# Completion semaphores for the key-stack loads of the cross-attention, indexed by buffer parity and head quad

A Trainium2 kernel in raw Bass, reviewed for correctness before it was run.

## The reference

~~~python
import numpy as np
import jax
import jax.numpy as jnp
def _softmax(x, axis=-1):
    return jax.nn.softmax(x, axis=axis)
def _gelu(x):
    return jax.nn.gelu(x, approximate=True)
def _silu(x):
    return jax.nn.silu(x)
def _sigmoid(x):
    return jax.nn.sigmoid(x)
def _layernorm(x, axis=-1, eps=1e-05):
    m = jnp.mean(x, axis=axis, keepdims=True)
    v = jnp.var(x, axis=axis, keepdims=True)
    return (x - m) / jnp.sqrt(v + eps)
def _scatter_add(tgt, idx, src, axis=0):
    return tgt.at[idx].add(src)
def _segment_sum(src, seg, n):
    return jax.ops.segment_sum(src, seg, n)
kernel_name = 'mk_perceiver_d1_seqx_r8_22f2fb'
def setup_inputs(seed: int=0):
    np.random.seed(seed)
    _w = jnp.asarray
    def _rec_inputs():
        import jax
        import jax.numpy as jnp
        _rk = jax.random.key(seed)
        x = -0.0002928 + 1 * jax.random.normal(jax.random.fold_in(_rk, 1), (4, 128, 128), jnp.float32)
        _lenS = 128 - jax.random.randint(jax.random.fold_in(_rk, 7), (4,), 0, max(1, 128 // 4) + 1, jnp.int32)
        _lenS2 = 2048 - jax.random.randint(jax.random.fold_in(_rk, 8), (4,), 0, max(1, 2048 // 4) + 1, jnp.int32)
        _ctx_1024P = jax.random.normal(jax.random.fold_in(_rk, 11), (4, 16, 128), jnp.float32)
        _ctx_1024c = jax.random.dirichlet(jax.random.fold_in(_rk, 511), 0.3 * jnp.ones((16,), jnp.float32), (4, 2048))
        _ctx_1024t = jnp.einsum('bsk,bkd->bsd', _ctx_1024c, _ctx_1024P)
        _ctx_1024t = _ctx_1024t * jax.lax.rsqrt(jnp.mean(jnp.square(_ctx_1024t)) + 1e-12) * 0.953939
        ctx_1024 = -1.39393e-06 + 0.999914 * (_ctx_1024t + 0.3 * jax.random.normal(jax.random.fold_in(_rk, 611), (4, 2048, 128), jnp.float32))
        _validS = jnp.arange(128)[None, :] < _lenS[:, None]
        _validS2 = jnp.arange(2048)[None, :] < _lenS2[:, None]
        _causal = jnp.tril(jnp.ones((128, 128), dtype=bool))
        mask_Bx1xSxS2_if1 = jnp.where(jnp.ones((4, 1, 128, 2048), dtype=bool), 1, 0).astype(jnp.int32)
        return (x, ctx_1024, mask_Bx1xSxS2_if1)
    x, ctx_1024, mask_Bx1xSxS2_if1 = _rec_inputs()
    def _L0_xattn_setup():
        import jax, jax.numpy as jnp
        import numpy as np
        D_MODEL = 128
        N_HEADS = 16
        D_K = D_MODEL // N_HEADS
        B, S = (2, 256)
        key = jax.random.key(seed)
        ks = jax.random.split(key, 12)
        sc = 1.0 / np.sqrt(D_MODEL)
        inp = {'q': jax.random.normal(ks[0], (B, S, D_MODEL), jnp.float32), 'k': jax.random.normal(ks[1], (B, S, D_MODEL), jnp.float32), 'v': jax.random.normal(ks[2], (B, S, D_MODEL), jnp.float32), 'mask': jnp.ones((B, 1, S, S), jnp.int32), 'Wq': jax.random.normal(ks[3], (D_MODEL, D_MODEL), jnp.float32) * sc, 'bq': jnp.zeros((D_MODEL,), jnp.float32), 'Wk': jax.random.normal(ks[4], (D_MODEL, D_MODEL), jnp.float32) * sc, 'bk': jnp.zeros((D_MODEL,), jnp.float32), 'Wv': jax.random.normal(ks[5], (D_MODEL, D_MODEL), jnp.float32) * sc, 'bv': jnp.zeros((D_MODEL,), jnp.float32), 'Wo': jax.random.normal(ks[6], (D_MODEL, D_MODEL), jnp.float32) * sc, 'bo': jnp.zeros((D_MODEL,), jnp.float32)}
        return inp
    _L0_xattn_all = _L0_xattn_setup()
    _L0_xattn_in = {k: v for k, v in _L0_xattn_all.items() if k in ('Wq', 'bq', 'Wk', 'bk', 'Wv', 'bv', 'Wo', 'bo')}
    del _L0_xattn_all
    def _L0_attn_setup():
        import jax, jax.numpy as jnp
        import numpy as np
        DIM = 128
        B, S = (4, 512)
        key = jax.random.key(seed)
        ks = jax.random.split(key, 7)
        s = 1.0 / np.sqrt(DIM)
        return {'x': jax.random.normal(ks[0], (B, S, DIM), dtype=jnp.float32), 'wq': jax.random.uniform(ks[1], (DIM, DIM), minval=-s, maxval=s, dtype=jnp.float32), 'bq': jax.random.uniform(ks[2], (DIM,), minval=-s, maxval=s, dtype=jnp.float32), 'wk': jax.random.uniform(ks[3], (DIM, DIM), minval=-s, maxval=s, dtype=jnp.float32), 'bk': jax.random.uniform(ks[4], (DIM,), minval=-s, maxval=s, dtype=jnp.float32), 'wv': jax.random.uniform(ks[5], (DIM, DIM), minval=-s, maxval=s, dtype=jnp.float32), 'bv': jax.random.uniform(ks[6], (DIM,), minval=-s, maxval=s, dtype=jnp.float32)}
    _L0_attn_all = _L0_attn_setup()
    _L0_attn_in = {k: v for k, v in _L0_attn_all.items() if k in ('wq', 'bq', 'wk', 'bk', 'wv', 'bv')}
    del _L0_attn_all
    def _L0_ffn_setup():
        import jax, jax.numpy as jnp
        import numpy as np
        D_MODEL = 128
        EXPANSION = 4
        D_HIDDEN = D_MODEL * EXPANSION
        NUM_STAGES = int(np.log2(D_HIDDEN))
        def butterfly(y, weights, dim):
            lead = y.shape[:-1]
            for stage in range(weights.shape[0]):
                s = 2 ** stage
                nb = dim // (2 * s)
                yr = y.reshape(*lead, nb, 2, s)
                a = yr[..., 0, :]
                b = yr[..., 1, :]
                w = weights[stage].reshape(nb, s, 2, 2)
                na = w[..., 0, 0] * a + w[..., 0, 1] * b
                nb2 = w[..., 1, 0] * a + w[..., 1, 1] * b
                y = jnp.stack([na, nb2], axis=-2).reshape(*lead, dim)
            return y
        key = jax.random.key(seed)
        ks = jax.random.split(key, 6)
        B, S = (4, 256)
        x = jax.random.normal(ks[0], (B, S, D_MODEL), jnp.float32)
        W_exp = jax.random.normal(ks[1], (D_MODEL, D_HIDDEN), jnp.float32) * 0.02
        b_exp = jnp.zeros((D_HIDDEN,), jnp.float32)
        up_weights = jax.random.normal(ks[2], (NUM_STAGES, D_HIDDEN // 2, 2, 2), jnp.float32) * 0.02
        up_bias = jnp.zeros((D_HIDDEN,), jnp.float32)
        down_weights = jax.random.normal(ks[3], (NUM_STAGES, D_HIDDEN // 2, 2, 2), jnp.float32) * 0.02
        W_con = jax.random.normal(ks[4], (D_HIDDEN, D_MODEL), jnp.float32) * 0.02
        b_con = jnp.zeros((D_MODEL,), jnp.float32)
        down_bias = jnp.zeros((D_MODEL,), jnp.float32)
        return dict(x=x, W_exp=W_exp, b_exp=b_exp, up_weights=up_weights, up_bias=up_bias, down_weights=down_weights, W_con=W_con, b_con=b_con, down_bias=down_bias)
    _L0_ffn_all = _L0_ffn_setup()
    _L0_ffn_in = {k: v for k, v in _L0_ffn_all.items() if k in ('W_exp', 'b_exp', 'up_weights', 'up_bias', 'down_weights', 'W_con', 'b_con', 'down_bias')}
    del _L0_ffn_all
    return {'x': x, 'ctx_1024': ctx_1024, 'mask_Bx1xSxS2_if1': mask_Bx1xSxS2_if1, 'L0_xattn_Wq': _L0_xattn_in['Wq'], 'L0_xattn_bq': _L0_xattn_in['bq'], 'L0_xattn_Wk': _L0_xattn_in['Wk'], 'L0_xattn_bk': _L0_xattn_in['bk'], 'L0_xattn_Wv': _L0_xattn_in['Wv'], 'L0_xattn_bv': _L0_xattn_in['bv'], 'L0_xattn_Wo': _L0_xattn_in['Wo'], 'L0_xattn_bo': _L0_xattn_in['bo'], 'L0_attn_wq': _L0_attn_in['wq'], 'L0_attn_bq': _L0_attn_in['bq'], 'L0_attn_wk': _L0_attn_in['wk'], 'L0_attn_bk': _L0_attn_in['bk'], 'L0_attn_wv': _L0_attn_in['wv'], 'L0_attn_bv': _L0_attn_in['bv'], 'L0_ffn_W_exp': _L0_ffn_in['W_exp'], 'L0_ffn_b_exp': _L0_ffn_in['b_exp'], 'L0_ffn_up_weights': _L0_ffn_in['up_weights'], 'L0_ffn_up_bias': _L0_ffn_in['up_bias'], 'L0_ffn_down_weights': _L0_ffn_in['down_weights'], 'L0_ffn_W_con': _L0_ffn_in['W_con'], 'L0_ffn_b_con': _L0_ffn_in['b_con'], 'L0_ffn_down_bias': _L0_ffn_in['down_bias']}
def reference(x, ctx_1024, mask_Bx1xSxS2_if1, L0_xattn_Wq, L0_xattn_bq, L0_xattn_Wk, L0_xattn_bk, L0_xattn_Wv, L0_xattn_bv, L0_xattn_Wo, L0_xattn_bo, L0_attn_wq, L0_attn_bq, L0_attn_wk, L0_attn_bk, L0_attn_wv, L0_attn_bv, L0_ffn_W_exp, L0_ffn_b_exp, L0_ffn_up_weights, L0_ffn_up_bias, L0_ffn_down_weights, L0_ffn_W_con, L0_ffn_b_con, L0_ffn_down_bias):
    import jax
    import jax.numpy as jnp
    def _L0_xattn_ref(q, k, v, mask, Wq, bq, Wk, bk, Wv, bv, Wo, bo):
        import jax, jax.numpy as jnp
        import numpy as np
        D_MODEL = 128
        N_HEADS = 16
        D_K = D_MODEL // N_HEADS
        B, S = (2, 256)
        bs = q.shape[0]
        def proj(x, W, b):
            y = x @ W + b
            return y.reshape(bs, -1, N_HEADS, D_K).transpose(0, 2, 1, 3)
        qh, kh, vh = (proj(q, Wq, bq), proj(k, Wk, bk), proj(v, Wv, bv))
        scores = jnp.einsum('bhqd,bhkd->bhqk', qh, kh) / jnp.sqrt(jnp.float32(D_K))
        scores = jnp.where(mask == 0, jnp.float32(-1000000000.0), scores)
        attn = jax.nn.softmax(scores, axis=-1)
        out = jnp.einsum('bhqk,bhkd->bhqd', attn, vh)
        concat = out.transpose(0, 2, 1, 3).reshape(bs, -1, N_HEADS * D_K)
        return concat @ Wo + bo
    def _L0_attn_ref(x, wq, bq, wk, bk, wv, bv):
        import jax, jax.numpy as jnp
        import numpy as np
        DIM = 128
        B, S = (4, 512)
        scale = x.shape[-1] ** (-0.5)
        q = x @ wq.T + bq
        k = x @ wk.T + bk
        v = x @ wv.T + bv
        scores = jnp.einsum('bqd,bkd->bqk', q, k) * scale
        attn = jax.nn.softmax(scores, axis=-1)
        return jnp.einsum('bqk,bkd->bqd', attn, v)
    def _L0_ffn_ref(x, W_exp, b_exp, up_weights, up_bias, down_weights, W_con, b_con, down_bias):
        import jax, jax.numpy as jnp
        import numpy as np
        D_MODEL = 128
        EXPANSION = 4
        D_HIDDEN = D_MODEL * EXPANSION
        NUM_STAGES = int(np.log2(D_HIDDEN))
        def butterfly(y, weights, dim):
            lead = y.shape[:-1]
            for stage in range(weights.shape[0]):
                s = 2 ** stage
                nb = dim // (2 * s)
                yr = y.reshape(*lead, nb, 2, s)
                a = yr[..., 0, :]
                b = yr[..., 1, :]
                w = weights[stage].reshape(nb, s, 2, 2)
                na = w[..., 0, 0] * a + w[..., 0, 1] * b
                nb2 = w[..., 1, 0] * a + w[..., 1, 1] * b
                y = jnp.stack([na, nb2], axis=-2).reshape(*lead, dim)
            return y
        h = jnp.einsum('bsd,dh->bsh', x, W_exp) + b_exp
        h = butterfly(h, up_weights, D_HIDDEN)
        h = jax.nn.gelu(h + up_bias, approximate=False)
        h = butterfly(h, down_weights, D_HIDDEN)
        y = jnp.einsum('bsh,hd->bsd', h, W_con) + b_con
        return y + down_bias
    x = x + _L0_xattn_ref(_layernorm(x, axis=-1), ctx_1024, ctx_1024, mask_Bx1xSxS2_if1, L0_xattn_Wq, L0_xattn_bq, L0_xattn_Wk, L0_xattn_bk, L0_xattn_Wv, L0_xattn_bv, L0_xattn_Wo, L0_xattn_bo)
    x = x + _L0_attn_ref(_layernorm(x, axis=-1), L0_attn_wq, L0_attn_bq, L0_attn_wk, L0_attn_bk, L0_attn_wv, L0_attn_bv)
    x = x + _L0_ffn_ref(_layernorm(x, axis=-1), L0_ffn_W_exp, L0_ffn_b_exp, L0_ffn_up_weights, L0_ffn_up_bias, L0_ffn_down_weights, L0_ffn_W_con, L0_ffn_b_con, L0_ffn_down_bias)
    return x
_drawn_inputs = setup_inputs
def setup_inputs(seed=0):
    import zlib
    import numpy as np
    out = dict(_drawn_inputs(seed))
    spreads = {'L0_xattn_bq': (0.0, 0.333),
     'L0_xattn_bk': (0.0, 0.8),
     'L0_xattn_bv': (0.0, 0.1),
     'L0_xattn_bo': (0.0, 0.1),
     'L0_ffn_b_exp': (0.0, 0.1),
     'L0_ffn_up_bias': (0.0, 0.1),
     'L0_ffn_b_con': (0.0, 0.1),
     'L0_ffn_down_bias': (0.0, 0.1)}
    factors = {'L0_attn_wq': 3.154, 'L0_attn_bq': 8.0, 'L0_attn_wk': 3.066, 'L0_attn_bk': 8.0}
    for name, (base, spread) in spreads.items():
        noise = np.random.default_rng([zlib.crc32(name.encode()), seed]).standard_normal(out[name].shape)
        drawn = base * np.exp(spread * noise) if base else spread * noise
        out[name] = jnp.asarray(drawn.astype(out[name].dtype))
    for name, factor in factors.items():
        out[name] = (out[name] * factor).astype(out[name].dtype)
    return out
~~~

## The kernel before

This version failed with a semaphore race:

~~~text
SemaphoreRace: SP (I-171) increments semaphore 130:k_in2 from 96 to 112 and is not ordered after PE (I-3163)'s wait for it >= 96, which can be met by SP (I-102) (incremented it to 16), SP (I-103) (incremented it to 32), SP (I-104) (incremented it to 48), SP (I-105) (incremented it to 64), SP (I-106) (incremented it to 80), SP (I-107) (incremented it to 96) and also by SP (I-103) (incremented it to 32), SP (I-104) (incremented it to 48), SP (I-105) (incremented it to 64), SP (I-106) (incremented it to 80), SP (I-107) (incremented it to 96) and this update: on hardware the wait may pass after either.
~~~

Parts that the change does not touch are left out, as marked.

~~~python
from contextlib import ExitStack
import concourse.bass as bass
from concourse import mybir
F32 = mybir.dt.float32
BF16 = mybir.dt.bfloat16
I32 = mybir.dt.int32
ALU = mybir.AluOpType
ACT = mybir.ActivationFunctionType
AX = mybir.AxisListType
EPS = 1e-5
ROW = (0, 8, 16, 24, 35, 43)
MAX_ROW = 32
ROWS = 51
K_PART = (0, 1, 2, 0, 0, 1)
Q_PART = (0, 0, 0, 2, 1, 1)
K_LOADS = ((0, 24, 3), (24, 8, 1), (35, 16, 2))
Q_LOADS = ((0, 32, 0), (35, 16, 4))
def perceiver_block(nc, x, ctxT_in, mask, w_q, w_k, w_v, w_o, a_wqT, a_wkT, a_wvT, w_exp, b_exp, w_up, w_block, w_row,
                    up_bias, w_down, w_conT, bias_cols, bias_rows, out, q_scratch, k_scratch, q_full, row_scratch):
    B, S, D = x.shape
    KEYS = ctxT_in.shape[2]
    H, DK = 16, 8
    KT = KEYS // 128
    PAIRS = H // 2
    QUADS = H // 4
    G = B * QUADS
    CHUNKS = KEYS // 512
    WAVES = G * CHUNKS
    HID = w_exp.shape[1]
    HB = HID // 128
    STAGES = w_up.shape[0]
    MROWS = 3
    assert S == 128 and D == 128 and CHUNKS == 4 and HB == 4
    with ExitStack() as es:
        def sb(name, shape, dt=F32):
            return es.enter_context(nc.sbuf_tensor(name, shape, dt))
        def psum(name, shape):
            return es.enter_context(nc.psum_tensor(name, shape, F32))
        def sem(name):
            return es.enter_context(nc.semaphore(name))
# ... lines 41 to 82 left out
        t_xnT = sb("t_xnT", [128, S])
        s_qT = sb("s_qT", [128, S])
        s_kT = sb("s_kT", [128, S])
        s_v = sb("s_v", [128, D])
        s_negmax = sb("s_negmax", [128, 1])
        s_sum = sb("s_sum", [128, 1])
        s_rsum = sb("s_rsum", [128, 1])
        s_p = sb("s_p", [128, S])
        s_pT = sb("s_pT", [128, S])
        x2 = sb("x2", [128, B, D])
        x2b = sb("x2b", [128, B, D])
        f_xnT = sb("f_xnT", [128, B * S])
        f_h = probs[:, 0, :, :, :].rearrange("p e h c -> p (e h) c")
        stage_w = sb("stage_w", [128, 2, 2 * HID])
        up_y = sb("up_y", [128, 2, HID])
        down_y = sb("down_y", [128, 2, HID])
        BLOCK = 32
        BLOCKS, INNER = HID // BLOCK, BLOCK.bit_length() - 1
        block_y = sb("block_y", [BLOCKS, 2, BLOCK])
        block_w = sb("block_w", [BLOCKS, INNER, 2 * BLOCK])
        row_y = sb("row_y", [BLOCK, 2, BLOCKS])
        row_w = sb("row_w", [BLOCK, STAGES - INNER, 2 * BLOCKS])
        bf_a, bf_b = qf, qrest
        up_bcol = sb("up_bcol", [128, HB])
        ub_col = sb("ub_col", [128, HB])
        w_dn = xnT[:].rearrange("p (j d) -> p j d", j=HB)
        y_sb = xn
        mask_min = sb("mask_min", [128, B])
        mask_low = sb("mask_low", [128, 1])
        flag_f = sb("flag_f", [1, 1])
        flag = sb("flag", [1, 1], I32)
        mask_sb = kstack[:, 0, :, :].rearrange("p a k -> p (a k)").bitcast(I32).rearrange("p (b k) -> p b k", b=B)
        g_mem = kstack[:].rearrange("p a b k -> p (a b k)").bitcast(F32)
        g_kT, g_keep, g_drop, g_s, g_pT, g_v, g_mask = (g_mem[:, KEYS * i:KEYS * i + KEYS] for i in range(7))
        g_q, g_qh, g_heads, g_negmax, g_sum = (g_mem[:, a:b] for a, b in (
            (14336, 14848), (14848, 14976), (14976, 14992), (14992, 14993), (14993, 14994)))
        ps_a = psum("ps_a", [128, 2, 512])
        ps_c = psum("ps_c", [128, 2, 2, 512])
        ps_o = psum("ps_o", [128, 512])
        ps_m = psum("ps_m", [128, 512])
        in_x, in_x1, in_wq, in_wk, in_wv, in_rows, in_tail = map(sem, ("in_x", "in_x1", "in_wq", "in_wk", "in_wv", "in_rows", "in_tail"))
        in_ctx = [sem(f"in_ctx{c}") for c in range(CHUNKS)]
        in_ffn, in_row, row_out = sem("in_ffn"), sem("in_row"), sem("row_out")
        in_stage = [sem("in_stage0"), sem("in_stage1")]
        q_out = [sem("q_out0"), sem("q_out1")]
        q_in = [sem("q_in0"), sem("q_in1")]
        k_out_first = [sem("k_out_first0"), sem("k_out_first1")]
        k_out = [sem(f"k_out{b}") for b in range(B)]
        k_in_first = [sem("k_in_first0"), sem("k_in_first1")]
        k_in = [sem(f"k_in{z}") for z in range(QUADS)]
        fill_in = sem("fill_in")
        y_out = sem("y_out")
        dve = sem("dve_chain")
        pool = sem("pool_chain")
        act = sem("act_chain")
        stage_done = sem("stage_done")
        consts = sem("consts")
        var_ready, rstd_ready, xn_ready, xnT_ps, xnT_ready, q_ps, qf_ready, q_split = map(
            sem, ("var_ready", "rstd_ready", "xn_ready", "xnT_ps", "xnT_ready", "q_ps", "qf_ready", "q_split"))
        k_ps, k1_ready, krest_ready, k2_ready, k3_ready, v_ps, v_ready, vt_ones = map(
            sem, ("k_ps", "k1_ready", "krest_ready", "k2_ready", "k3_ready", "v_ps", "v_ready", "vt_ones"))
        a_ps, a_max, pv_done = map(sem, ("a_ps", "a_max", "pv_done"))
        b_ps = [sem("b_ps0"), sem("b_ps1")]
        p_ready = [sem("p_ready0"), sem("p_ready1")]
        negmax_ready, mparts_ready, m_ps, m_ready = map(sem, ("negmax_ready", "mparts_ready", "m_ps", "m_ready"))
        oT_ready, o_ps, osum_ready, att_ready = map(sem, ("oT_ready", "o_ps", "osum_ready", "att_ready"))
        tail_ps, tail_sb, t_var, t_rs, x1v_ready, xo_ready, t_xn_ready, s_max_ready = map(
            sem, ("tail_ps", "tail_sb", "t_var", "t_rs", "x1v_ready", "xo_ready", "t_xn_ready", "s_max_ready"))
        up_b_ready, down_ready, out_bias_ready, up_ps, gelu_ready, dn_tps, w_dn_ready, dn_ps, y_ready = map(
            sem, ("up_b_ready", "down_ready", "out_bias_ready", "up_ps", "gelu_ready", "dn_tps", "w_dn_ready", "dn_ps", "y_ready"))
        mask_in = sem("mask_in")
        mask_read, low_ready, low_ps, low_read, flag_ready = map(
            sem, ("mask_read", "low_ready", "low_ps", "low_read", "flag_ready"))
        q_saved, g_in_q, g_in_mask, g_mask_read, g_k_ready, g_qh_ready, g_s_ps, g_max_ready, g_p_ready = map(
            sem, ("q_saved", "g_in_q", "g_in_mask", "g_mask_read", "g_k_ready", "g_qh_ready", "g_s_ps", "g_max_ready", "g_p_ready"))
        g_pT_ps, g_pT_ready, g_o_ps, g_o_read, g_dve = map(
            sem, ("g_pT_ps", "g_pT_ready", "g_o_ps", "g_o_read", "g_dve"))
        def chain_of(eng, s):
            n = [0]
            def link(ins, wait=True):
                n[0] += 1
                ins.then_inc(s, 1)
                if wait:
                    eng.wait_ge(s, n[0])
            return link
        LEAD = 6
        TAIL = ["turn_att", "project", "turn_x1", "qkv", "scores", "turn_p", "self_out", "turn_x2"]
        TAIL_AT = dict(zip(((2, 1), (3, 1), (6, 1), (7, 1), (8, 1), (10, 1), (11, 1), (14, 1)), TAIL))
        PREP_AT = {(0, 0): ("k", 0), (1, 1): ("k", 1), (4, 0): ("k", 2), (5, 1): ("k", 3),
                   (8, 0): ("v", 0), (9, 1): ("v", 1), (12, 0): ("v", 2), (13, 1): ("v", 3)}
        def shared_task(n, place):
            b, at = divmod(n, CHUNKS * QUADS)
            g, c = divmod(n, CHUNKS)
            if (c, place) == (1, 0) and g >= 1:
                return "out", g - 1, "out", 0
            if (c, place) == (3, 0) and g + 1 < G:
                return "max", g + 1, "max", 0
            if (n, place) == (WAVES - 1, 1):
                return "ffn", 0, "down", 0
            if 1 <= b and b + 1 < B and (at, place) in PREP_AT:
                return ("prep", b + 1) + PREP_AT[at, place]
            if b >= 1 and (at, place) in TAIL_AT:
                return "tail", b - 1, TAIL_AT[at, place], 0
            return None
        def freed_by(task):
            kind, b, what, c = task
            if kind == "out":
                return osum_ready, b + 1
            if kind == "max":
                return m_ready, 2 * (b + 1)
            if kind == "ffn":
                return w_dn_ready, 1
            if kind == "prep" and what == "v":
                return v_ready, CHUNKS * b + c + 1
            if kind == "prep":
                return (g_k_ready, CHUNKS * (b - B) + c + 1) if b >= B else (krest_ready, CHUNKS * b + c + 1)
            return tail_sb, len(TAIL) * b + TAIL.index(what) + 1
        K_BANK = (ps_c[:, 0, 0, :], ps_c[:, 0, 1, :], ps_c[:, 1, 0, :], ps_c[:, 1, 1, :])
        V_BANK = (ps_a[:, 0, :], ps_a[:, 1, :], ps_o[:], ps_m[:])
        K1_BANK = (ps_a[:, 0, :], ps_a[:, 1, :], ps_o[:], ps_m[:])
        V1_BANK = (ps_a[:, 0, :], ps_a[:, 1, :], ps_o[:], ps_m[:])
        order = ([("max", 0, "max", 0)] + [shared_task(n, place) for n in range(WAVES) for place in range(2)]
                 + [("out", G - 1, "out", 0)] + [("tail", B - 1, what, 0) for what in TAIL])
        order = [t for t in order if t]
        before = {order[0]: (v_ready, 2 * CHUNKS)}
        for task, earlier in zip(order[1:], order):
            before[task] = freed_by(earlier)
        G_PREP = [("k", c) for c in range(CHUNKS)] + [("v", c) for c in range(CHUNKS)]
        general = [t for b in range(B, 2 * B) for t in [("prep", b) + p for p in G_PREP] + [("tail", b, what, 0) for what in TAIL]]
        before[general[0]] = (y_ready, B)
        for task, earlier in zip(general[1:], general):
            before[task] = freed_by(earlier)
        PHASES = ((0, 1), (1, B))
        WARM, KEEP = 16, 8
        UP_BANK = (ps_c[:, 0, 0, :], ps_c[:, 0, 1, :], ps_c[:, 1, 0, :], ps_c[:, 1, 1, :])
        DOWN_BANK = (ps_a[:, 0, :], ps_a[:, 1, :], ps_o[:], ps_m[:])
        FFN_PHASES = ((0, B - 1), (B - 1, B))
        def g_bank(c):
            return ps_c[:, c // 2, c % 2, :]
        PIECES = [("blocks", 0)] + [("stage", n) for n in range(STAGES)] + [("row", 0)] + [("stage", n) for n in range(STAGES, 2 * STAGES)]
        QUOTA = (2, 2, 2, 2, 1, 1, 1, 2, 1, 1, 1, 2, 1, 2, 1, 2)
        pieces_of, at_piece = [], 0
        for quota in QUOTA:
            pieces_of.append(PIECES[at_piece:at_piece + quota])
            at_piece += quota
        pieces_of[-1] = pieces_of[-1] + PIECES[at_piece:]
        def masked(eng):
            eng.wait_ge(flag_ready, 1)
            return eng.If(eng.value_load(flag[:], min_val=0, max_val=1) == 1)
        block = es.enter_context(nc.Block())
        def put_k(eng, b, c0, c1, done):
            eng.wait_ge(k3_ready, CHUNKS * b + c1)
            eng.dma_start(k_scratch[b % 2, :, :, 512 * c0:512 * c1].rearrange("i f k -> f i k"),
                          kparts[:, :, 512 * c0:512 * c1]).then_inc(done, 16)
        def get_k(eng, b, z, c0, c1, done):
            for row, n, parts in K_LOADS:
                for h in range(2):
                    src = k_scratch[b % 2, 0:parts, :, 512 * c0:512 * c1].rearrange("i (d z e h) k -> (i d) z e h k", d=DK, z=QUADS, e=2)
                    eng.dma_start(kstack[64 * h + row:64 * h + row + n, b % 2, 2 * z:2 * z + 2, 512 * c0:512 * c1],
                                  src[:, z, :, h, :]).then_inc(done, 16)
        def put_q(eng, i):
            b0, b1 = PHASES[i]
            sl = slice(S * b0, S * b1)
            eng.wait_ge(q_split, 3 * i + 3)
            for s0, parts in ((0, (0, 1)), (3, (2, 3)), (4, (1, 2))):
                n = 3 if s0 == 0 else 1 if s0 == 3 else 2
                eng.dma_start(q_scratch[s0:s0 + n, :, sl].rearrange("s f c -> f s c"),
                              qparts[:, parts[0]:parts[1], sl].broadcast_to([128, n, S * (b1 - b0)])).then_inc(q_out[i], 16)
        def get_q(eng, i):
            b0, b1 = PHASES[i]
            sl = slice(S * b0, S * b1)
            eng.wait_ge(q_out[i], 48)
            for row, n, s0 in Q_LOADS:
                for h in range(2):
                    src = q_scratch[s0:s0 + n // DK, :, sl].rearrange("s (d p h) c -> (s d) p h c", d=DK, h=2)
                    eng.dma_start(qstack[64 * h + row:64 * h + row + n, :, sl], src[:, :, h, :]).then_inc(q_in[i], 16)
        @block.sync
        def _(sp):
            def load_ctx(b, c):
                if b >= 1:
                    sp.wait_ge(v_ps, CHUNKS * (b - 1) + c + 1)
                    sp.wait_ge(k_ps, CHUNKS * (b - 1) + c + 1)
                sp.dma_start(ctxT[:, 512 * c:512 * c + 512], ctxT_in[b % B, :, 512 * c:512 * c + 512]).then_inc(in_ctx[c], 16)
            def load_stage(n):
                src = w_up[n] if n < STAGES else w_down[2 * STAGES - 1 - n]
                if n >= 2:
                    sp.wait_ge(stage_done, n - 1)
                sp.dma_start(stage_w[:, n % 2, :], src.partition_broadcast(128)).then_inc(in_stage[n % 2], 16)
            sp.dma_start(x_sb[:, 0, :], x[0]).then_inc(in_x, 16)
            sp.dma_start(wq_sb[:], w_q).then_inc(in_wq, 16)
            for c in range(1, CHUNKS):
                load_ctx(0, c)
            sp.dma_start(wv_sb[:], w_v).then_inc(in_wv, 16)
            sp.dma_start(x_sb[:, 1:B, :], x[1:B].rearrange("b s d -> s b d")).then_inc(in_x1, 16)
            sp.wait_ge(consts, 4)
            for h in range(2):
                sp.dma_start(kstack[64 * h + MAX_ROW:64 * h + MAX_ROW + MROWS, :, :, :].rearrange("m a p k -> m (a p k)").bitcast(F32)
                             .rearrange("m (n c) -> m n c", c=256),
                             fill[:, 0:1, :].broadcast_to([MROWS, PAIRS * KEYS // 256, 256])).then_inc(fill_in, 16)
                sp.dma_start(qstack[64 * h + MAX_ROW:64 * h + MAX_ROW + MROWS, :, :].rearrange("m p c -> m (p c)").bitcast(F32)
                             .rearrange("m (n c) -> m n c", c=256),
                             fill[:, 1:2, :].broadcast_to([MROWS, PAIRS * B * S // 512, 256])).then_inc(fill_in, 16)
            put_q(sp, 0)
            put_k(sp, 0, 0, 2, k_out_first[0])
            sp.wait_ge(k_out_first[0], 16)
            get_k(sp, 0, 0, 0, 2, k_in_first[0])
            sp.wait_ge(k_out_first[1], 16)
            get_k(sp, 0, 0, 2, 4, k_in_first[1])
            for c in range(CHUNKS):
                load_ctx(1, c)
            for z in range(1, QUADS):
                get_k(sp, 0, z, 0, CHUNKS, k_in[z])
            put_q(sp, 1)
            sp.wait_ge(qf_ready, 2)
            sp.dma_start(q_full, qf[:]).then_inc(q_saved, 16)
            sp.dma_start(block_y[:, 0, :], b_exp.rearrange("o (p c) -> (o p) c", p=BLOCKS)).then_inc(in_ffn, 16)
            sp.dma_start(block_w[:], w_block).then_inc(in_ffn, 16)
            sp.dma_start(up_y[:, 0, :], w_exp).then_inc(in_ffn, 16)
            load_stage(0)
            load_stage(1)
            sp.dma_start(rows[:].rearrange("p r d -> p (r d)"), bias_rows.partition_broadcast(128)).then_inc(in_rows, 16)
            sp.dma_start(down_y[:, STAGES % 2, :], w_conT).then_inc(in_ffn, 16)
            sp.dma_start(row_w[:], w_row).then_inc(in_ffn, 16)
            sp.dma_start(ub_col[:], up_bias).then_inc(in_ffn, 16)
            get_q(sp, 1)
            for dst, src in ((wo_sb, w_o), (aq_sb, a_wqT), (ak_sb, a_wkT), (av_sb, a_wvT)):
                sp.dma_start(dst[:], src).then_inc(in_tail, 16)
            for c in range(CHUNKS):
                put_k(sp, 1, c, c + 1, k_out[1])
            for c in range(CHUNKS):
                load_ctx(2, c)
            sp.wait_ge(k_out[1], 16 * CHUNKS)
            for z in range(QUADS):
                get_k(sp, 1, z, 0, CHUNKS, k_in[z])
            for g in range(G):
                b, z = divmod(g, QUADS)
                if 1 <= b < B - 1:
                    if z == 0:
                        for other in range(QUADS):
                            sp.wait_ge(k_in[other], 96 * (b + (other > 0)))
                    if z < 2:
                        put_k(sp, b + 1, 2 * z, 2 * z + 1, k_out[b + 1])
                        put_k(sp, b + 1, 2 * z + 1, 2 * z + 2, k_out[b + 1])
                for what, n in pieces_of[g]:
                    if what == "row":
                        continue
                    if what == "blocks":
                        sp.wait_ge(row_out, 16)
                        sp.dma_start(row_y[:, 0, :], row_scratch.rearrange("o (p c) -> c (o p)", c=BLOCK),
                                     allow_slow_non_contiguous=True).then_inc(in_row, 16)
                    elif n + 2 < 2 * STAGES:
                        load_stage(n + 2)
                if 1 <= b < B - 1:
                    if z == 1:
                        sp.wait_ge(k_out[b + 1], 16 * CHUNKS)
                        for h in range(2):
                            sp.wait_ge(b_ps[h], 2 * CHUNKS * QUADS * b)
                        for other in range(QUADS):
                            get_k(sp, b + 1, other, 0, CHUNKS, k_in[other])
                    if z >= 2 and b + 2 < B:
                        load_ctx(b + 2, 2 * z - 4)
                        load_ctx(b + 2, 2 * z - 3)
                if g == G - QUADS:
                    for h in range(2):
                        sp.wait_ge(b_ps[h], 2 * CHUNKS * QUADS * (B - 1))
                    for m in range(B):
                        sp.dma_start(mask_sb[:, m, :], mask[m, 0]).then_inc(mask_in, 16)
            def store(turn):
                for b in range(B):
                    sp.wait_ge(y_ready, B * turn + b + 1)
                    sp.dma_start(out[b], y_sb[:, b, :]).then_inc(y_out, 16)
                sp.wait_ge(y_out, 16 * B * (turn + 1))
            store(0)
            with masked(sp):
                sp.dma_start(g_q, q_full).then_inc(g_in_q, 16)
                for b in range(B):
                    for c in range(CHUNKS):
                        load_ctx(B + b, c)
                    if b >= 1:
                        sp.wait_ge(g_mask_read, b)
                    sp.dma_start(g_mask.bitcast(I32), mask[b, 0]).then_inc(g_in_mask, 16)
                store(1)
        @block.gpsimd
        def _(gp):
            link = chain_of(gp, pool)
            link(nc.gpsimd.memset(ident[:], 0.0))
            link(nc.gpsimd.affine_select(out=ident[:], in_=ident[:], compare_op=ALU.not_equal, fill=1.0, base=0,
                                         pattern=[[-1, 128]], channel_multiplier=1))
            nc.gpsimd.tensor_copy(identb[:], ident[:]).then_inc(consts, 1)
            nc.gpsimd.memset(neg_half[:], -0.5).then_inc(consts, 1)
            nc.gpsimd.memset(fill[:, 0, :], 1.0019378662109375).then_inc(consts, 1)
            nc.gpsimd.memset(fill[:, 1, :], 0.0).then_inc(consts, 1)
            nc.gpsimd.memset(mparts[:], 0.0).then_inc(consts, 1)
            def split_second(b, c):
                n = CHUNKS * b + c
                gp.wait_ge(krest_ready, n + 1)
                sl = slice(512 * c, 512 * c + 512)
                nc.gpsimd.tensor_copy(kparts[:, 1, sl], krest[:, c % 2, :]).then_inc(k2_ready, 1)
            def split_third(b, c):
                n = CHUNKS * b + c
                gp.wait_ge(k2_ready, n + 1)
                sl = slice(512 * c, 512 * c + 512)
                nc.gpsimd.tensor_tensor(kparts[:, 2, sl], krest[:, c % 2, :], kparts[:, 1, sl],
                                        ALU.subtract).then_inc(k3_ready, 1)
            def split_max(g):
                i = g % 2
                gp.wait_ge(negmax_ready, g + 1)
                if g >= 2:
# ... lines 391 to 405 left out
            def butterfly(s, by_row, y, turn, weights, done=None):
# ... lines 407 to 410 left out
                first, second = (yr[:, :, e:e + 1, :].broadcast_to(shape) for e in range(2))
                w0, w1 = (weights[:, :, :, e, :] if by_row else weights[:, :, e, :, :] for e in range(2))
                a, b = bf_a[0:parts, 0:size], bf_b[0:parts, 0:size]
                va, vb = (t.rearrange("p (n i s) -> p n i s", i=2, s=s) for t in (a, b))
# ... lines 415 to 417 left out
                if done is None:
                    link(added)
                else:
                    added.then_inc(done, 1)
            def piece(what, n):
# ... lines 423 to 429 left out
                elif what == "row":
# ... lines 431 to 437 left out
                    nc.gpsimd.tensor_tensor(up_bcol[:], up_bcol[:], ub_col[:], ALU.add).then_inc(up_b_ready, 1)
                else:
                    gp.wait_ge(in_stage[n % 2], 16 * (n // 2 + 1))
                    if n >= 1:
                        gp.wait_ge(stage_done, n)
                    up = n < STAGES
                    butterfly(2 ** (n if up else 2 * STAGES - 1 - n), up, up_y if up else down_y, n, stage_w[:, n % 2, :], stage_done)
            gp.wait_ge(consts, 2)
            for i, (b0, b1) in enumerate(PHASES):
# ... lines 447 to 461 left out
            for g in range(G):
                b, z = divmod(g, QUADS)
                thirds = 1 <= b < B - 1 and z < 2
                if b >= 1 and z == 1:
# ... lines 466 to 494 left out
        def _(act_e):
            link = chain_of(act_e, act)
            def take(task, src):
# ... lines 498 to 500 left out
                if what == "max":
                    act_e.wait_ge(m_ps, b + 1)
                    g_b, z = divmod(b, QUADS)
                    for h in range(2):
                        at = 64 * h + MAX_ROW
# ... lines 506 to 513 left out
                elif what == "k":
# ... lines 515 to 517 left out
                    elif b == 1:
                        for s in k_out_first:
                            act_e.wait_ge(s, 16)
                    else:
                        act_e.wait_ge(k_out[b - 1], 16 * CHUNKS)
                    nc.scalar.activation(kparts[:, 0, sl], src, ACT.Identity, bias=cols[:, 1:2]).then_inc(k1_ready, 1)
                elif what == "v":
                    act_e.wait_ge(v_ps, n + 1)
                    if b >= 2:
                        act_e.wait_ge(pv_done, CHUNKS * QUADS * (b - 1))
                    nc.scalar.copy(vt[:, b % 2, 4 * c:4 * c + 4, :, 0:DK],
                                   src.rearrange("p (t h d) -> p t h d", t=4, h=H)).then_inc(v_ready, 1)
                elif kind == "tail":
                    if what in ("project", "self_out"):
                        return
                    act_e.wait_ge(tail_ps, len(TAIL) * b + TAIL.index(what) + 1)
                    if what == "turn_att":
# ... lines 535 to 583 left out
            for n in range(WAVES):
# ... lines 585 to 587 left out
                exp_half(n, 0, 1)
                done = shared_task(n - 1, 1) if n else None
                if done and done[2] not in ("scores", "down"):
                    take(done, ps_m[:])
# ... lines 592 to 635 left out
        def _(ve):
# ... lines 637 to 658 left out
            def take_sums(g):
                ve.wait_ge(o_ps, g + 1)
                b, z = divmod(g, QUADS)
                src = ps_m[:, 0:128].rearrange("q (j d) -> q j d", j=4)[:, :, 0:DK + 1]
                nc.vector.tensor_copy(osum[:, b % 2, 4 * z:4 * z + 4, :], src).then_inc(osum_ready, 1)
            def normalise(b):
                if b < B:
                    ve.wait_ge(osum_ready, QUADS * (b + 1))
                if b >= 1:
                    ve.wait_ge(tail_ps, len(TAIL) * (b - 1) + 1)
# ... lines 669 to 673 left out
            def take(task, src):
                kind, b, what, c = task
                if what == "k" and b < B:
                    split_rest(b, c, src)
                    return
                if kind != "tail" or what not in ("project", "scores", "self_out"):
                    return
                if what == "self_out":
                    ve.wait_ge(tail_sb, len(TAIL) * b + TAIL.index("scores") + 1)
# ... lines 683 to 704 left out
            def tail_norm(b, second):
                ve.wait_ge(t_rs, 2 * b + second + 1)
                nc.vector.tensor_scalar(t_xn[:], x2[:, b % B, :] if second else x1[:], t_mom[:, 0:1], t_rstd[:],
                                        ALU.subtract, ALU.mult).then_inc(t_xn_ready, 1)
            def search_mask(b):
# ... lines 710 to 766 left out
            for n in range(WAVES):
                g, c = divmod(n, CHUNKS)
                b, z = divmod(g, QUADS)
                ahead = n + LEAD < WAVES
                done, now = (shared_task(n - 1, 1) if n else None), shared_task(n, 0)
                if ahead:
                    wave_max(n + LEAD, 0)
# ... lines 774 to 777 left out
                if now and now[0] == "out":
                    take_sums(now[1])
                    if now[1] % QUADS == QUADS - 1:
                        normalise(now[1] // QUADS)
                if ahead:
                    wave_max(n + LEAD, 1)
# ... lines 784 to 812 left out
            with masked(ve):
# ... lines 814 to 816 left out
                for b in range(B):
# ... lines 818 to 821 left out
                    LINKS = 2 * CHUNKS
# ... lines 823 to 844 left out
        def _(pe):
# ... lines 846 to 860 left out
                    ins.then_inc(dn_tps, 1)
                elif what == "k":
                    pe.wait_ge(in_ctx[c], 16 * (b + 1))
                    pe.wait_ge(in_wk, 32)
                    nc.tensor.matmul(dst, wk_sb[:], ctxT[:, 512 * c:512 * c + 512], start=True, stop=True).then_inc(k_ps, 1)
                elif what == "v":
                    pe.wait_ge(in_ctx[c], 16 * (b + 1))
                    pe.wait_ge(in_wv, 16)
                    for t in range(4):
                        key = 512 * c + 128 * t
                        ins = nc.tensor.matmul(dst[:, 128 * t:128 * t + 128], ctxT[:, key:key + 128], wv_sb[:],
                                               start=True, stop=True)
                    ins.then_inc(v_ps, 1)
                elif what == "turn_att":
                    pe.wait_ge(att_ready, b + 1)
                    nc.tensor.transpose(dst[:, 0:S], att[:], ident[:]).then_inc(tail_ps, 1)
                elif what == "project":
                    pe.wait_ge(in_tail, 64)
                    nc.tensor.matmul(dst[:, 0:D], attT[:], wo_sb[:], start=True, stop=True).then_inc(tail_ps, 1)
                elif what in ("turn_x1", "turn_x2"):
                    pe.wait_ge(t_xn_ready, 2 * b + 1 + (what == "turn_x2"))
                    nc.tensor.transpose(dst[:, 0:S], t_xn[:], ident[:]).then_inc(tail_ps, 1)
                elif what == "qkv":
                    nc.tensor.matmul(dst[:, 0:S], aq_sb[:], t_xnT[:], start=True, stop=True)
                    nc.tensor.matmul(dst[:, S:2 * S], ak_sb[:], t_xnT[:], start=True, stop=True)
                    nc.tensor.matmul(dst[:, 2 * S:2 * S + D], t_xnT[:], av_sb[:], start=True, stop=True).then_inc(tail_ps, 1)
                elif what == "scores":
                    nc.tensor.matmul(dst[:, 0:S], s_qT[:], s_kT[:], start=True, stop=True).then_inc(tail_ps, 1)
                elif what == "turn_p":
                    nc.tensor.transpose(dst[:, 0:S], s_p[:], ident[:]).then_inc(tail_ps, 1)
                elif what == "self_out":
                    nc.tensor.matmul(dst[:, 0:D], s_pT[:], s_v[:], start=True, stop=True).then_inc(tail_ps, 1)
            def put_shared(task):
                pe.wait_ge(*before[task])
                if task[0] == "tail" and task[2] != TAIL[0]:
                    pe.wait_ge(tail_sb, len(TAIL) * task[1] + TAIL.index(task[2]))
                put(task, ps_m[:])
            def by_query(m, e, h):
                g, c = divmod(m, CHUNKS)
                b, z = divmod(g, QUADS)
                p = 2 * z + e
                if (e, h) == (0, 0):
                    if g == 0:
                        if c == 0:
                            pe.wait_ge(q_in[0], 64)
                            pe.wait_ge(fill_in, 64)
                        if c % 2 == 0:
                            pe.wait_ge(k_in_first[c // 2], 96)
                    elif c == 0:
                        pe.wait_ge(k_in[z], 96 * (b + (z > 0)))
                        if (b, z) == (1, 0):
                            pe.wait_ge(q_in[1], 64)
                if m >= 1 and h == 0:
                    pe.wait_ge(a_max, 2 * (m - 1) + e + 1)
                at = slice(64 * h, 64 * h + ROWS)
                nc.tensor.matmul(ps_c[:, e, h, :], qstack[at, p, S * b:S * b + S],
                                 kstack[at, b % 2, p, 512 * c:512 * c + 512], start=True, stop=True).then_inc(a_ps, 1)
            def by_key(n, e, h):
                g, c = divmod(n, CHUNKS)
                b, z = divmod(g, QUADS)
                p = 2 * z + e
                if c == 0:
                    pe.wait_ge(m_ready, 2 * (g + 1))
                if 2 * n + e >= 1:
                    pe.wait_ge(p_ready[h], 2 * n + e)
                at = slice(64 * h, 64 * h + ROWS)
                for t in range(4):
                    key = 512 * c + 128 * t
                    ins = nc.tensor.matmul(ps_a[:, h, 128 * t:128 * t + 128], kstack[at, b % 2, p, key:key + 128],
                                           qstack[at, p, S * b:S * b + S], start=True, stop=True)
                ins.then_inc(b_ps[h], 1)
            def outputs(n):
                g, c = divmod(n, CHUNKS)
                b, z = divmod(g, QUADS)
                for h in range(2):
                    pe.wait_ge(p_ready[h], 2 * n + 2)
                if c == 0:
                    if z == 0:
                        pe.wait_ge(v_ready, CHUNKS * (b + 1))
                    if g >= 1:
                        pe.wait_ge(oT_ready, g)
                for t in range(4):
                    for e in range(2):
                        for h in range(2):
                            j = 2 * e + h
                            ins = nc.tensor.matmul(ps_o[32 * j:32 * j + DK + 1, 0:S], vt[:, b % 2, 4 * c + t, 4 * z + j, :],
                                                   probs[:, n % 2, e, h, 128 * t:128 * t + 128],
                                                   start=(c == 0 and t == 0), stop=(c == CHUNKS - 1 and t == 3))
                ins.then_inc(pv_done, 1)
            def turn_xn(i):
                for b in range(*PHASES[i]):
                    pe.wait_ge(xn_ready, b + 1)
                    ins = nc.tensor.transpose(ps_o[:, S * b:S * b + S], xn[:, b, :], ident[:])
                ins.then_inc(xnT_ps, 1)
            def project_q(i):
                sl = slice(S * PHASES[i][0], S * PHASES[i][1])
                pe.wait_ge(xnT_ready, i + 1)
                nc.tensor.matmul(ps_m[:, sl], wq_sb[:], xnT[:, sl], start=True, stop=True).then_inc(q_ps, 1)
            def keep_clock(n, dst):
# ... lines 960 to 1070 left out
def kernel(**inputs):
# ... lines 1072 to 1074 left out
    def arr(name):
        return np.asarray(inputs[name])
    def flat(a):
        return a.reshape(1, -1)
    heads, dk = 16, 8
    perm = np.arange(heads * dk).reshape(heads, dk).T.reshape(-1)
# ... lines 1081 to 1104 left out
    aps = [nc.dram_tensor(f"in_{n}", a.shape, mybir.dt.from_np(a.dtype), kind="ExternalInput").ap() for n, a in arrays.items()]
    shape = arrays["x"].shape
    keys = arrays["ctxT"].shape[2]
    out = nc.dram_tensor("out_x", shape, F32, kind="ExternalOutput").ap()
    q_scratch = nc.dram_tensor("q_scratch", (6, 128, shape[0] * shape[1]), BF16).ap()
    k_scratch = nc.dram_tensor("k_scratch", (2, 3, 128, keys), BF16).ap()
    q_full = nc.dram_tensor("q_full", (128, shape[0] * shape[1]), F32).ap()
    row_scratch = nc.dram_tensor("row_scratch", arrays["b_exp"].shape, F32).ap()
    perceiver_block(nc, *aps, out, q_scratch, k_scratch, q_full, row_scratch)
    got = run_bass_kernel_spmd(nc, [{f"in_{n}": a for n, a in arrays.items()}], core_ids=[0])
    return got.results[0]["out_x"]
~~~

## The change

The key stack and its DRAM scratch each hold two batches, so loads for one batch are issued while the previous batch is still being used. Each load group except those of batch 0's quad 0 now signals a semaphore chosen by batch parity and head quad, so loads of neighbouring batches never count on the same semaphore. A helper, `k_loaded`, gives the semaphore and count that mean a batch's quad has arrived. TensorE uses it before reading the stack, and the sync queue uses it before overwriting the scratch.

~~~diff
--- before.py
+++ after.py
@@ -128,9 +128,9 @@
         q_in = [sem("q_in0"), sem("q_in1")]
         k_out_first = [sem("k_out_first0"), sem("k_out_first1")]
         k_out = [sem(f"k_out{b}") for b in range(B)]
         k_in_first = [sem("k_in_first0"), sem("k_in_first1")]
-        k_in = [sem(f"k_in{z}") for z in range(QUADS)]
+        k_in = [[sem(f"k_in{i}{z}") for z in range(QUADS)] for i in range(2)]
         fill_in = sem("fill_in")
         y_out = sem("y_out")
         dve = sem("dve_chain")
         pool = sem("pool_chain")
@@ -211,8 +211,10 @@
         general = [t for b in range(B, 2 * B) for t in [("prep", b) + p for p in G_PREP] + [("tail", b, what, 0) for what in TAIL]]
         before[general[0]] = (y_ready, B)
         for task, earlier in zip(general[1:], general):
             before[task] = freed_by(earlier)
+        def k_loaded(b, z):
+            return k_in[b % 2][z], 96 * (b // 2 + ((b % 2, z) != (0, 0)))
         PHASES = ((0, 1), (1, B))
         WARM, KEEP = 16, 8
         UP_BANK = (ps_c[:, 0, 0, :], ps_c[:, 0, 1, :], ps_c[:, 1, 0, :], ps_c[:, 1, 1, :])
         DOWN_BANK = (ps_a[:, 0, :], ps_a[:, 1, :], ps_o[:], ps_m[:])
@@ -290,9 +292,9 @@
             get_k(sp, 0, 0, 2, 4, k_in_first[1])
             for c in range(CHUNKS):
                 load_ctx(1, c)
             for z in range(1, QUADS):
-                get_k(sp, 0, z, 0, CHUNKS, k_in[z])
+                get_k(sp, 0, z, 0, CHUNKS, k_in[0][z])
             put_q(sp, 1)
             sp.wait_ge(qf_ready, 2)
             sp.dma_start(q_full, qf[:]).then_inc(q_saved, 16)
             sp.dma_start(block_y[:, 0, :], b_exp.rearrange("o (p c) -> (o p) c", p=BLOCKS)).then_inc(in_ffn, 16)
@@ -312,15 +314,15 @@
             for c in range(CHUNKS):
                 load_ctx(2, c)
             sp.wait_ge(k_out[1], 16 * CHUNKS)
             for z in range(QUADS):
-                get_k(sp, 1, z, 0, CHUNKS, k_in[z])
+                get_k(sp, 1, z, 0, CHUNKS, k_in[1][z])
             for g in range(G):
                 b, z = divmod(g, QUADS)
                 if 1 <= b < B - 1:
                     if z == 0:
                         for other in range(QUADS):
-                            sp.wait_ge(k_in[other], 96 * (b + (other > 0)))
+                            sp.wait_ge(*k_loaded(b - 1, other) if (b, other) != (1, 0) else (k_in_first[1], 96))
                     if z < 2:
                         put_k(sp, b + 1, 2 * z, 2 * z + 1, k_out[b + 1])
                         put_k(sp, b + 1, 2 * z + 1, 2 * z + 2, k_out[b + 1])
                 for what, n in pieces_of[g]:
@@ -337,9 +339,9 @@
                         sp.wait_ge(k_out[b + 1], 16 * CHUNKS)
                         for h in range(2):
                             sp.wait_ge(b_ps[h], 2 * CHUNKS * QUADS * b)
                         for other in range(QUADS):
-                            get_k(sp, b + 1, other, 0, CHUNKS, k_in[other])
+                            get_k(sp, b + 1, other, 0, CHUNKS, k_in[(b + 1) % 2][other])
                     if z >= 2 and b + 2 < B:
                         load_ctx(b + 2, 2 * z - 4)
                         load_ctx(b + 2, 2 * z - 3)
                 if g == G - QUADS:
@@ -906,9 +908,9 @@
                             pe.wait_ge(fill_in, 64)
                         if c % 2 == 0:
                             pe.wait_ge(k_in_first[c // 2], 96)
                     elif c == 0:
-                        pe.wait_ge(k_in[z], 96 * (b + (z > 0)))
+                        pe.wait_ge(*k_loaded(b, z))
                         if (b, z) == (1, 0):
                             pe.wait_ge(q_in[1], 64)
                 if m >= 1 and h == 0:
                     pe.wait_ge(a_max, 2 * (m - 1) + e + 1)
~~~

## The check

The check is the build for the chip, then a run in the instruction-level simulator with its race detector on. The run must end, and the outputs must be finite and agree with the reference within bounds. The ways it can end:

A. it passes
B. a data race: two accesses to the same memory (SBUF, PSUM or DRAM) that nothing orders, a PSUM bank conflict among them
C. a semaphore race: a wait that different increments can meet, or an increment or clear that is not ordered with a wait and can change what the wait sees
D. deadlock or hang: instructions wait on each other for ever, whether the build finds the cycle, the simulator stops, or the run times out
E. NaN or inf turns up in an output or on the way
F. wrong values: finite, but they differ from the reference by more than the check allows
G. a read of memory that was never written or still holds another tile's data, or an access out of bounds
H. the build refuses the kernel: no space, an operand or instruction that the hardware rules do not allow, or a check of the builder such as low-precision accumulation
I. the chip stops the program with an error

## The review, before the run

**Counts, k_in (highest risk).** One `get_k` issues three loads for each of two halves, so it adds 6 × 16 = 96.
- `k_in[0][0]` is raised only by batch 2, because batch 0 quad 0 uses `k_in_first`. `k_loaded(2, 0)` gives 96·(1+0) = 96, which is correct.
- `k_in[0][1..3]` are raised by batches 0 and 2. The waits are 96·(0+1) = 96 and 96·(1+1) = 192.
- `k_in[1][0..3]` are raised by batches 1 and 3. The waits are 96 and 192.

Every wait equals the full sum of the loads issued to that point, so no wait asks for too much or too little.

**The old race.** Batch 1's loads no longer touch the semaphores on which TensorE waits for batch 0. The next increments of `k_in[0][z]` are batch 2's, issued at g = 5. They follow `sp.wait_ge(b_ps[h], 2 * CHUNKS * QUADS * b)`, which is 32 for both h. `b_ps` reaches 32 only when all 16 waves of `by_key` for batch 0 are done. On TensorE each batch-0 `by_query`, with its wait for 96, comes before that.

For `k_in[1][z]`, batch 3's loads come at g = 9 after `b_ps` ≥ 64, which lies after every batch-1 wait. The sync queue's own waits at g = 4 and g = 8 precede those loads in program order. No increment is left concurrent with a lower wait on these semaphores.

**k_scratch reuse.** `put_k(2)` at g = 4 overwrites half 0, which batch 0's loads read.
- Quads 1 to 3 are covered by `k_loaded(0, other)`, and the second half of quad 0 by `(k_in_first[1], 96)`.
- `k_in_first[0]` is not waited for here. It is ordered indirectly: TensorE waits for it in wave 0, long before the batch-2 key projection that leads to `k3_ready` ≥ 9, on which `put_k` waits.
- `put_k(3)` at g = 8 overwrites half 1, and `k_loaded(1, other)` = 96 covers all four quads.

The old waits also covered the newer batch's loads. Those read the other half, so dropping that wait loses nothing.

**kstack reuse.** `get_k(2)` overwrites half 0 after `b_ps` ≥ 32, and `get_k(3)` overwrites half 1 after 64. The mask loads alias half 0 and follow `b_ps` ≥ 96, after batch 2's last read. The constant rows 32 to 34 lie outside the ranges in `K_LOADS`.

**Read after write.** `get_k(b+1)` follows `k_out[b+1]` ≥ 64, the sum of four stores.

**Deadlock.** The sync queue's waits became weaker. TensorE needs batch 2's quad 0 at about wave 26 (LEAD = 6). The loads at g = 5 need key preparation up to place (5,1), wave 21, and the end of batch 0. Batch 3 repeats this 16 waves later. No cycle shows.

**Other shared DMA semaphores.**
- `in_ctx[c]`: each reload waits for `k_ps` and `v_ps` of the previous batch, so it follows the earlier waits.
- `in_stage`: a reload waits for `stage_done`, which follows GpSimd's wait.
- `fill_in` 64, `q_in` 64, `q_out` 48 and `in_tail` 64 are all full sums.
- `in_ffn` and `mask_in` each collect several loads, and their waits are among the omitted lines. A partial wait there would race.

**Syntax and resources.** `sp.wait_ge(*k_loaded(...) if ... else (...))` unpacks the whole conditional. The names `k_in00` to `k_in13` are unique. Four semaphores are added. The failing message numbers `k_in2` as 130, and about 76 declared names follow it, so the count stays below the 256 that the Trainium skill's architecture overview gives.

**Numerics and shapes.** No arithmetic, shape or address changed.

**Least trust.** The stretch after batch 1's loads deserves the least trust, above all `mask_in`/`search_mask` and the `in_ffn` waits. The earlier run stopped before most of that stretch could be judged, and its consumers are not shown. Within the visible code every suspicion closes.

Chances: A 0.74, B 0.06, C 0.09, D 0.04, E 0.01, F 0.03, G 0.01, H 0.01, I 0.01.

Forecast: A.

## The result

The version passed the check. It also gave the right result on a Trainium2 chip.

## Why

The message on the earlier version fixes the mechanism. TensorE's wait for `k_in2` at 96 could be met by the six increments I-102 to I-107. The update I-171 from 96 to 112 had no order with that wait. Six increments of 16 are one full `get_k`, so the first set is batch 0's quad 2 and I-171 is the first load of batch 1's. The last wait before batch 1's loads is `sp.wait_ge(k_out[1], 16 * CHUNKS)`; by the message, neither it nor any earlier wait in that queue holds the loads until TensorE has passed its batch-0 wait on `k_in2`.

**Parity removes that pair.** Batch 0 now raises `k_in[0][z]` and batch 1 raises `k_in[1][z]`. The next increments of the first set are batch 2's, in the trip g = 5. They stand behind `sp.wait_ge(b_ps[h], 2 * CHUNKS * QUADS * b)`, which is 32. `by_key` raises each `b_ps[h]` twice a wave, so 32 means all 16 waves of batch 0. Those waves need batch 0's maxima (`m_ready`), hence its score matmuls and their waits. Batch 3's loads at g = 9 stand behind 64 in the same way.

**Counts.** `96 * (b // 2 + ((b % 2, z) != (0, 0)))` gives 96 for batch 1, all quads. Batch 2 gets 96 for quad 0 and 192 for quads 1 to 3; batch 3 gets 192 throughout. Quad 0 of parity 0 is one load group (96) short because batch 0's quad 0 goes through `k_in_first`. Each value is the full sum issued so far.

**Two slips that would have broken it (neither was run).**
- Keeping the old term `(z > 0)` would give batch 1's quad 0 a wait of 0, so TensorE could read half 1 of `kstack` before its loads land.
- Writing `k_in[b % 2][other]` in the loop would send batch 2's loads to parity 1. `k_in[0][0]` would stay at 0, and the later wait for 96 could never be met. The detector might report a race on parity 1 before that.

**`k_scratch` reuse.** The sync queue now waits for batch b−1's loads before `put_k(b + 1)`, which are the loads that read the half being overwritten. `k_loaded(0, 0)` would give a count of 0, so the line substitutes `(k_in_first[1], 96)`. `k_in_first[0]` is covered only indirectly. `put_k` for batch 2 needs `k3_ready` of at least 9. That needs batch 2's first key projection, whose `before` entry is `m_ready` at 10, from group 4's maximum. TensorE has then passed all its batch-0 waits on `k_in_first` and `k_in`. The same chain covers the other batch-0 loads too, so those sync-queue waits look like a second guard; a version without them was not run.

**What the evidence does not settle.** The only difference between the two versions is this change, and the new one passed. That pins the cause of the earlier message, but not which of the new sync-queue waits are needed. The drawn mask is all ones, so the `masked` branches were most likely not entered; the lines that compute `flag` are left out. The passing run therefore probably says little about that path.

## On a chip

The tool message warns that "on hardware the wait may pass after either", and the Trainium skill's DMA page says a DMA's per-engine completions can arrive while an earlier DMA on the same semaphore is unfinished; full-sum waits with no later load in flight, as on the `k_in` semaphores here, close that. One right result on a Trainium2 chip is reported, but other timings and, most likely, the `masked` branches remain untried.

## The review in hindsight

The forecast was right. The deciding step was the one that took the new semaphores in both directions: every wait equals the full sum issued so far, and "The next increments of `k_in[0][z]` are batch 2's, issued at g = 5", behind `b_ps` at 32. It also found the indirect cover for `k_in_first[0]`, which no line at the overwrite states.

The deadlock paragraph is thinner than it reads. "The sync queue's waits became weaker" bears on whether the change adds a cycle: the queue's new waits are for loads that it issued earlier itself, and TensorE waits for no load that it did not wait for before. It does not show that there was none before, since the earlier version stopped on the race. Between `put_k` and `get_k` the same queue also runs `load_stage(n + 2)`, which waits for `stage_done`: 8 at g = 4 and 9 at g = 5, counted from `QUOTA`. Those waits on GpSimd were not traced before "No cycle shows".

It also did not note that the all-ones mask probably leaves the `masked` branches out of the check.

## What to carry to other kernels

When loads for the next buffer are issued while a consumer may still be waiting on the current one, check that they do not raise the same semaphore; a wait for the exact sum so far is not enough if a later increment can come first. The Trainium skill's DMA page gives the rule as one semaphore per in-flight slot, not one per stream. After such a split, recount every wait, above all for a first buffer loaded through other semaphores, and find the wait that holds each semaphore's next use until its earlier waits have passed.
